# A change to a kernel

A Trainium2 kernel in raw Bass. Each change is traced through the code before it is run; then its result is given, and at the end why.

## The inputs

From the reference program:

~~~python
kernel_name = 'mk_seq_postln_d1_jaxref_r8_d8bcbc'
_drawn_inputs = setup_inputs
def setup_inputs(seed: int=0):
    np.random.seed(seed)
    _w = jnp.asarray
    def _L0_attn_setup():
        import jax, jax.numpy as jnp
        import numpy as np
        NUM_HEADS = 16
        key = jax.random.key(seed)
        ks = jax.random.split(key, 5)
        B, S, D = (2, 256, 128)
        q = jax.random.normal(ks[0], (B, S, D), dtype=jnp.float32)
        k = jax.random.normal(ks[1], (B, S, D), dtype=jnp.float32)
        v = jax.random.normal(ks[2], (B, S, D), dtype=jnp.float32)
        in_w = jax.random.normal(ks[3], (3 * D, D), dtype=jnp.float32) * 0.02
        qkv_bias = jnp.zeros((3 * D,), dtype=jnp.float32)
        out_w = jax.random.normal(ks[4], (D, D), dtype=jnp.float32) * 0.02
        out_b = jnp.zeros((D,), dtype=jnp.float32)
        return {'q': q, 'k': k, 'v': v, 'in_w': in_w, 'qkv_bias': qkv_bias, 'out_w': out_w, 'out_b': out_b}
    _L0_attn_in = _L0_attn_setup()
    def _L0_ffn_setup():
        import jax, jax.numpy as jnp
        import numpy as np
        DIM = 128
        HIDDEN = 384
        SCALE = 1.0 / 127.0
        def _dequant(w_int, dtype):
            return w_int.astype(dtype) * jnp.asarray(SCALE, dtype)
        key = jax.random.key(seed)
        k_x, k_g, k_u, k_d = jax.random.split(key, 4)
        x = jax.random.normal(k_x, (4, 256, DIM), dtype=jnp.float32)
        w_gate = jax.random.randint(k_g, (HIDDEN, DIM), -127, 128, dtype=jnp.int32)
        w_up = jax.random.randint(k_u, (HIDDEN, DIM), -127, 128, dtype=jnp.int32)
        w_down = jax.random.randint(k_d, (DIM, HIDDEN), -127, 128, dtype=jnp.int32)
        return {'x': x, 'w_gate': w_gate, 'w_up': w_up, 'w_down': w_down}
    _L0_ffn_in = _L0_ffn_setup()
    _d = {'L0_attn_q': _L0_attn_in['q'], 'L0_attn_k': _L0_attn_in['k'], 'L0_attn_v': _L0_attn_in['v'], 'L0_attn_in_w': _L0_attn_in['in_w'], 'L0_attn_qkv_bias': _L0_attn_in['qkv_bias'], 'L0_attn_out_w': _L0_attn_in['out_w'], 'L0_attn_out_b': _L0_attn_in['out_b'], 'L0_ffn_w_gate': _L0_ffn_in['w_gate'], 'L0_ffn_w_up': _L0_ffn_in['w_up'], 'L0_ffn_w_down': _L0_ffn_in['w_down']}
    _x0 = _d['L0_attn_q']
    _d['L0_attn_q'] = jax.random.normal(jax.random.fold_in(jax.random.key(seed), 1), (8, 512, 128), dtype=_x0.dtype)
    del _x0
    return _d
def setup_inputs(seed=0):
    import zlib
    import numpy as np
    out = dict(_drawn_inputs(seed))
    spreads = {'L0_attn_qkv_bias': (0.0, 0.1), 'L0_attn_out_b': (0.0, 0.1)}
    factors = {'L0_attn_in_w': 8.0}
    for name, (base, spread) in spreads.items():
        noise = np.random.default_rng([zlib.crc32(name.encode()), seed]).standard_normal(out[name].shape)
        drawn = base * np.exp(spread * noise) if base else spread * noise
        out[name] = jnp.asarray(drawn.astype(out[name].dtype))
    for name, factor in factors.items():
        out[name] = (out[name] * factor).astype(out[name].dtype)
    return out
~~~

## The kernel

This version passes the check below. Parts that the changes do not touch are left out, as marked.

~~~python
from contextlib import ExitStack
import numpy as np
import concourse.bass as bass
from concourse import mybir
ALU = mybir.AluOpType
ACT = mybir.ActivationFunctionType
AX = mybir.AxisListType
F32 = mybir.dt.float32
BF16 = mybir.dt.bfloat16
I32 = mybir.dt.int32
P = 128
H = 16
HD = 8
G = 4
J = H // G
NT = 4
EPS = 1e-5
WEIGHT_SCALE = 1.0 / 127.0
PRODUCTS = 6
ROWS = HD * PRODUCTS
SHIFT_ROW = 96
SCORE_ROWS = 96
BANKS = 3
OROWS = 32
TWO_ONES = float(np.uint32(0x3F803F80).view(np.float32))
def transformer_layer(nc, x, in_w, qkv_bias, out_w, out_b, w_gate, w_up, w_down, out):
    B, S, D = x.shape
    HID = w_gate.shape[0]
    C = HID // P
    assert D == P and S == NT * P and HID == C * P and D == H * HD
    SCALING = float(HD) ** 0.5
    q_scratch = nc.dram_tensor("q_scratch", (B, P, PRODUCTS, S), BF16, kind="Internal").ap()
    k_scratch = nc.dram_tensor("k_scratch", (B, P, PRODUCTS, S), BF16, kind="Internal").ap()
    o_scratch = nc.dram_tensor("o_scratch", (B, H, OROWS, S), F32, kind="Internal").ap()
    r_scratch = nc.dram_tensor("r_scratch", (B, H, S), F32, kind="Internal").ap()
    x_rows = x.rearrange("b (t p) d -> b p t d", p=P)
    out_rows = out.rearrange("b (t p) d -> b p t d", p=P)
    q_stacks = q_scratch.rearrange("b (g j d) c s -> b g (d c) j s", g=G, j=J)
    k_stacks = k_scratch.rearrange("b (g j d) c s -> b g (d c) j s", g=G, j=J)
    with ExitStack() as ctx:
# ... lines 41 to 44 left out
        def sem(name):
            return ctx.enter_context(nc.semaphore(name))
        ident = sb("ident", [P, P])
        in_w_sb = sb("in_w_sb", [P, 3, P])
        out_w_sb = sb("out_w_sb", [P, P])
        w_int = sb("w_int", [P, 3, C, P], I32)
        w_deq = sb("w_deq", [P, 3, C, P])
        wT = sb("wT", [P, 4, P])
        gateT = sb("gateT", [P, C * P])
        upT = sb("upT", [P, C * P])
        downT = sb("downT", [P, C, P])
        bias_col = sb("bias_col", [P, 3])
        bias_q = sb("bias_q", [P, 1])
# ... lines 58 to 63 left out
        xT = sb("xT", [P, S])
        q_full = sb("q_full", [P, S])
        k_full = sb("k_full", [P, S])
        q_rest = sb("q_rest", [P, S])
        k_rest = sb("k_rest", [P, S])
        q_parts = sb("q_parts", [P, 3, S], BF16)
        k_parts = sb("k_parts", [P, 3, S], BF16)
        v_rows = sb("v_rows", [P, NT, P])
        q_stack = sb("q_stack", [P, G, J, S], BF16)
        k_stack = sb("k_stack", [P, G, J, S], BF16)
        v_ones = sb("v_ones", [P, G, NT, J, OROWS])
        neg_max = sb("neg_max", [P, 2, J * NT])
        shift_parts = sb("shift_parts", [J * NT, 2, P], BF16)
        probs = sb("probs", [P, 2, J, S])
        o_raw = sb("o_raw", [P, 2, S])
        oT = sb("oT", [P, S])
        sums = sb("sums", [P, H * S // P])
        recips = sb("recips", [P, H * S // P])
        recip_rows = sb("recip_rows", [P, S])
        oT_norm = sb("oT_norm", [P, S])
# ... lines 84 to 92 left out
        x1T = sb("x1T", [P, S])
        tanh = sb("tanh", [P, S])
        gated = sb("gated", [P, S])
        up_rows = sb("up_rows", [P, S])
        hidden = sb("hidden", [P, C, S])
        result = sb("result", [P, NT, P])
        ps_b = psum("ps_b", [P, BANKS, S])
        ps_a = psum("ps_a", [P, BANKS, S])
        ps_o = psum("ps_o", [P, S])
        ps_m = psum("ps_m", [P, S])
        w_loaded = sem("w_loaded")
        bias_loaded = sem("bias_loaded")
        x_loaded = sem("x_loaded")
        ident_zero = sem("ident_zero")
        ident_made = sem("ident_made")
        stacks_zero = sem("stacks_zero")
        const_made = sem("const_made")
        bias_q_made = sem("bias_q_made")
        w_scaled = sem("w_scaled")
        w_transposed = sem("w_transposed")
        w_ready = sem("w_ready")
        ffn_w_loaded = sem("ffn_w_loaded")
        xT_made = sem("xT_made")
        xT_kept = sem("xT_kept")
        q_made = sem("q_made")
        k_made = sem("k_made")
        q_kept = sem("q_kept")
        k_kept = sem("k_kept")
        q_chain = sem("q_chain")
        k_chain = sem("k_chain")
        v_made = sem("v_made")
        v_kept = sem("v_kept")
        v_filled = sem("v_filled")
        q_stored = sem("q_stored")
        k_stored = sem("k_stored")
        stack_filled = [sem(f"stack_filled{g}") for g in range(G)]
# ... lines 129 to 163 left out
        y2_mv = sem("y2_mv")
        var2_ready = sem("var2_ready")
        rstd2_ready = sem("rstd2_ready")
# ... lines 167 to 172 stand in the diff
            post = not known or i >= 1
            v_ahead = not known or i + 1 <= LAST
            proj = not known or i + 2 <= LAST
            return rest, post, v_ahead, proj
        def since(tile, before):
            if tile >= BANKS or before == 0:
                return BANKS
# ... lines 180 to 185 stand in the diff
            with eng.Fori(2, B - 2) as i:
                batch_round(i)
            batch_round(B - 2)
            batch_round(B - 1)
        block = ctx.enter_context(nc.Block())
        @block.sync
        def _(sp):
            sp.dma_start(x_in[:, :, :], x_rows[0]).then_inc(x_loaded, 16)
            sp.dma_start(in_w_sb[:, :, :], in_w.rearrange("(c p) d -> p c d", p=P)).then_inc(w_loaded, 16)
            sp.dma_start(out_w_sb[:, :], out_w).then_inc(w_loaded, 16)
            sp.dma_start(w_int[:, 0, :, :], w_gate.rearrange("(c p) d -> p c d", p=P)).then_inc(ffn_w_loaded, 16)
            sp.dma_start(w_int[:, 1, :, :], w_up.rearrange("(c p) d -> p c d", p=P)).then_inc(ffn_w_loaded, 16)
            sp.dma_start(w_int[:, 2, :, :], w_down.rearrange("p (c n) -> p c n", c=C)).then_inc(ffn_w_loaded, 16)
            def load_x(n):
# ... lines 200 to 222 stand in the diff
                sp.wait_ge(shift_split, 2 * (G * i + ahead) + 2)
                for c in range(2):
                    row = q_stack[SHIFT_ROW + c:SHIFT_ROW + c + 1, g, :, :].rearrange("o j s -> o (j s)")
                    sp.dma_start(row, shift_parts[:, c, :]).then_inc(shift_filled[g], 16)
            def store_o(i, behind):
                g = G - behind
                sp.wait_ge(o_kept, G * i + g + 1)
                sp.dma_start(o_scratch[i, J * g:J * g + J].rearrange("j r s -> (j r) s"), o_raw[:, g % 2, :]
                             ).then_inc(o_stored[g % 2], 16)
            def normalizer(n):
# ... lines 233 to 241 left out
                sp.dma_start(recip_rows[:, :],
                             r_scratch[n].rearrange("h (o s) -> h o s", o=1).to_broadcast([H, HD, S])
                             ).then_inc(recip_loaded, 16)
            def reload_x(n):
                if not isinstance(n, int) or n >= 1:
# ... lines 247 to 249 left out
                sp.wait_ge(result_made, n + 1)
                sp.dma_start(out_rows[n], result[:, :, :]).then_inc(result_stored, 16)
            load_x(1)
# ... lines 253 to 264 stand in the diff
                    if exists(i, g + 3):
                        if not (isinstance(i, int) and i == 0 and g == 0):
                            sp.wait_ge(b_scored, 16 * (G * i + g))
# ... lines 268 to 274 stand in the diff
                    elif post:
                        store_o(i - 1, 1)
                    if g == 0 and post:
# ... lines 278 to 280 left out
                        store_result(i - 2)
                    if g == 2 and proj:
# ... lines 283 to 288 stand in the diff
            reload_x(LAST)
            store_result(LAST - 1)
            for half in range(2):
                ts = slice(2 * half, 2 * half + 2)
# ... lines 293 to 296 left out
        def _(pe):
            pe.wait_ge(ident_made, 1)
# ... lines 299 to 304 stand in the diff
            def turn_x(n):
                pe.wait_ge(x_loaded, 16 * n + 16)
# ... lines 307 to 321 stand in the diff
                g = ahead % G
                a = 16 * (G * i + ahead) + 4 * t + j
                free = a - since(tile, before) + 1
                if not isinstance(free, int) or free > 0:
                    pe.wait_ge(a_reduced, free)
                pe.matmul(ps_a[:, tile % BANKS, :], q_stack[0:SCORE_ROWS, g, j, t * P:(t + 1) * P],
                          k_stack[0:SCORE_ROWS, g, j, :], start=True, stop=True).then_inc(a_scored, 1)
            def wait_stack(i, ahead):
                pe.wait_ge(stack_filled[ahead % G], 32 * (i + ahead // G) + 32)
            def score_b(i, g, t, j):
                tile = 4 * (NT * g + t) + j
                free = 64 * i + tile - since(tile, 64) + 1
                if not isinstance(free, int) or free > 0:
                    pe.wait_ge(exp_done, free)
                pe.matmul(ps_b[:, tile % BANKS, :], k_stack[:, g, j, t * P:(t + 1) * P], q_stack[:, g, j, :],
                          start=True, stop=True).then_inc(b_scored, 1)
            def weigh_values(i, slot):
                g, t = slot // NT, slot % NT
                pe.wait_ge(exp_done, 4 * (16 * i + slot) + 4)
                if t == 0:
                    pe.wait_ge(v_filled, G * i + g + 1)
                    if not isinstance(i, int) or G * i + g >= 1:
                        pe.wait_ge(o_kept, G * i + g)
                for j in range(J):
                    last = pe.matmul(ps_o[OROWS * j:OROWS * j + OROWS, :], v_ones[:, g, t, j, :],
                                     probs[:, t % 2, j, :], start=(t == 0), stop=(t == NT - 1))
                last.then_inc(pv_done, 1)
            def turn_shift(i, ahead):
                pe.wait_ge(a_reduced, 16 * (G * i + ahead) + 16)
                pe.transpose(ps_m[0:J * NT, 0:P], neg_max[:, ahead % 2, :], ident[:, :]).then_inc(shift_turned, 1)
            def project_out(n):
                pe.wait_ge(o_normed, n + 1)
                for t in range(NT):
                    last = pe.matmul(ps_m[:, t * P:(t + 1) * P], oT_norm[:, t * P:(t + 1) * P], wT[:, 3, :],
                                     start=True, stop=True)
                last.then_inc(out_made, 1)
            def turn_x1(n):
                pe.wait_ge(x1_made, n + 1)
                for t in range(NT):
                    last = pe.transpose(ps_m[:, t * P:(t + 1) * P], x1[:, t, :], ident[:, :])
                last.then_inc(x1T_made, 1)
            def gate(n, c, bank):
                pe.wait_ge(x1T_kept, n + 1)
                pe.matmul(bank, gateT[:, c * P:(c + 1) * P], x1T[:, :], start=True, stop=True
                          ).then_inc(gate_made, 1)
            def up(n, c, bank):
                pe.matmul(bank, upT[:, c * P:(c + 1) * P], x1T[:, :], start=True, stop=True
                          ).then_inc(up_made, 1)
            def down(n, half, bank):
                pe.wait_ge(hidden_done, C * n + C)
                for t in (2 * half, 2 * half + 1):
                    for c in range(C):
                        last = pe.matmul(bank[:, t * P:(t + 1) * P], hidden[:, c, t * P:(t + 1) * P],
# ... lines 375 to 403 stand in the diff
                rest, post, v_ahead, proj = whole(i)
                n = i - 1
                if slot == 0 and rest:
                    split_of(i, 1)
                    down(i - 2, 0, ps_m)
                if slot == 1 and rest:
                    pe.wait_ge(y2_made, 2 * (i - 2) + 1)
                    down(i - 2, 1, ps_m)
                if slot == 2 and v_ahead:
# ... lines 413 to 426 stand in the diff
                    else:
                        split_of(i, 2)
                    project_out(n)
# ... lines 430 to 436 stand in the diff
                if slot == 9 and post:
                    gate(n, 0, ps_m[:, :])
                if slot == 10 and post:
                    pe.wait_ge(gated_done, C * n + 1)
                    up(n, 0, ps_m[:, :])
                if slot == 12 and post:
                    if exists(i, 4):
                        split_of(i, 4)
                    else:
                        pe.wait_ge(up_kept, C * n + 1)
                    gate(n, 1, ps_m[:, :])
                if slot == 13 and post:
                    pe.wait_ge(gated_done, C * n + 2)
                    up(n, 1, ps_m[:, :])
                if slot == 14 and post:
                    pe.wait_ge(up_kept, C * n + 2)
                    gate(n, 2, ps_m[:, :])
                if slot == 15 and post:
                    pe.wait_ge(gated_done, C * n + 3)
# ... lines 456 to 462 stand in the diff
                elif g == 1:
                    if proj:
                        pe.wait_ge(xT_kept, i + 3)
                    elif v_ahead:
                        pe.wait_ge(v_kept, i + 2)
                    else:
                        pe.wait_ge(y2_made, 2 * (i - 1))
                elif g == 2:
                    if proj:
# ... lines 472 to 500 stand in the diff
            rounds(pe, batch_round)
            weigh_values(LAST, G * NT - 1)
            pe.wait_ge(up_kept, C * LAST)
            down(LAST - 1, 0, ps_m)
            pe.wait_ge(y2_made, 2 * (LAST - 1) + 1)
            down(LAST - 1, 1, ps_m)
# ... lines 507 to 510 left out
            for c in range(C):
                gate(LAST, c, ps_b[:, c, :])
                up(LAST, c, ps_a[:, c, :])
            pe.wait_ge(o_kept, G * B)
            for half, bank in enumerate((ps_o, ps_m)):
                down(LAST, half, bank)
        @block.scalar
        def _(act):
            with nc.allow_non_contiguous_dma(reason="a bias per partition, 384 numbers once"):
                act.dma_start(bias_col[:, :], qkv_bias.rearrange("(c p) -> p c", p=P)).then_inc(bias_loaded, 16)
            bias_2d = qkv_bias.rearrange("(a n) -> a n", a=1)
            act.dma_start(v_bias[:, :], bias_2d[:, 2 * P:3 * P].to_broadcast([P, P])).then_inc(bias_loaded, 16)
            act.dma_start(o_bias[:, :], out_b.rearrange("(a n) -> a n", a=1).to_broadcast([P, P])
                          ).then_inc(bias_loaded, 16)
            def keep_weights(w, dst, src):
                act.wait_ge(w_transposed, w + 1)
                act.copy(dst, src).then_inc(w_ready, 1)
            def keep_xT(n):
                act.wait_ge(xT_made, n + 1)
# ... lines 530 to 555 stand in the diff
                if j == 0 and (not isinstance(s, int) or s >= 2):
                    act.wait_ge(pv_done, s - 1)
                act.activation(probs[:, slot % 2, j, :], ps_b[:, (4 * slot + j) % BANKS, :], ACT.Exp
                               ).then_inc(exp_done, 1)
            def keep_o(i, g):
                act.wait_ge(pv_done, NT * (G * i + g) + NT)
                if not isinstance(i, int) or G * i + g >= 2:
                    act.wait_ge(o_stored[g % 2], 16 * (2 * i + g // 2))
                act.copy(o_raw[:, g % 2, :], ps_o[:, :]).then_inc(o_kept, 1)
            def keep_x1T(n):
                act.wait_ge(x1T_made, n + 1)
                act.copy(x1T[:, :], ps_m[:, :]).then_inc(x1T_kept, 1)
            def gate_tanh(n, c):
                act.wait_ge(gate_made, C * n + c + 1)
                if not isinstance(n, int) or C * n + c >= 1:
                    act.wait_ge(gated_done, C * n + c)
                act.activation(tanh[:, :], ps_m[:, :], ACT.Tanh, scale=0.5).then_inc(tanh_done, 1)
            def keep_up(n, c):
                act.wait_ge(up_made, C * n + c + 1)
                if not isinstance(n, int) or C * n + c >= 1:
# ... lines 576 to 594 stand in the diff
                    g, t = slot // NT, slot % NT
                    exponentials(i, slot, 0)
# ... lines 597 to 609 stand in the diff
                        gate_tanh(i - 1, (10, 13, 15).index(slot))
                    if post and slot in (11, 14):
# ... lines 612 to 616 left out
                    elif t == 0 and (not isinstance(i, int) or i > 0):
# ... lines 618 to 623 left out
            for c in range(C):
                act.wait_ge(gate_made, C * LAST + c + 1)
# ... lines 626 to 638 stand in the diff
                dve.wait_ge(chain, 3 * n + 1)
                dve.tensor_copy(parts[:, 1, :], rest[:, :]).then_inc(chain, 1)
                dve.wait_ge(chain, 3 * n + 2)
                dve.tensor_tensor(parts[:, 2, :], rest[:, :], parts[:, 1, :], ALU.subtract).then_inc(chain, 1)
            def maxima(i, ahead, t, j, tile):
                a = 16 * (G * i + ahead) + 4 * t + j
                dve.wait_ge(a_scored, a + 1)
                dve.tensor_reduce(neg_max[:, ahead % 2, NT * j + t:NT * j + t + 1], ps_a[:, tile % BANKS, :],
                                  AX.X, ALU.max, negate=True).then_inc(a_reduced, 1)
            def split_shift(i, ahead):
                u = G * i + ahead
                dve.wait_ge(shift_turned, u + 1)
                if not isinstance(i, int) or u >= 1:
# ... lines 652 to 654 left out
                dve.tensor_copy(shift_parts[:, 0, :], ps_m[0:J * NT, 0:P]).then_inc(shift_split, 1)
                dve.wait_ge(shift_split, 2 * u + 1)
                dve.tensor_tensor(shift_parts[:, 1, :], ps_m[0:J * NT, 0:P], shift_parts[:, 0, :],
                                  ALU.subtract).then_inc(shift_split, 1)
            def reciprocals(n):
                dve.wait_ge(o_loaded, 32 * n + 32)
                if not isinstance(n, int) or n >= 1:
                    dve.wait_ge(recip_stored, 16 * n)
                dve.reciprocal(recips[:, :], sums[:, :]).then_inc(recip_done, 1)
            def moments(y, ts, done):
                for t in ts:
                    last = dve.bn_stats(stats[:, t, :], y[:, t, :])
                last.then_inc(done, 1)
            def aggregate(ts, aggregated):
                for t in ts:
                    last = dve.bn_aggr(mean_var[:, t, :], stats[:, t, :])
                last.then_inc(aggregated, 1)
            def normalize(dst, y, ts, done):
                for t in ts:
                    last = dve.tensor_scalar(dst[:, t, :], y[:, t, :], mean_var[:, t, 0:1], rstd[:, t:t + 1],
                                             ALU.subtract, ALU.mult)
                last.then_inc(done, 1)
            def residual_1(n):
                dve.wait_ge(out_made, n + 1)
                dve.wait_ge(x_bias_added, n + 1)
                dve.tensor_tensor(y1[:, :, :], ps_m[:, :].rearrange("p (t n) -> p t n", t=NT),
                                  x_biased[:, :, :], ALU.add).then_inc(y1_made, 1)
            def gate_product(n, c, t, bank, out):
                dve.wait_ge(tanh_done, C * n + c + 1)
                if not isinstance(n, int) or C * n + c >= 1:
                    dve.wait_ge(hidden_done, C * n + c)
                dve.scalar_tensor_tensor(out=out, in0=t, scalar=1.0, in1=bank, op0=ALU.add, op1=ALU.mult
                                         ).then_inc(gated_done, 1)
            def residual_2(n, half, bank):
                dve.wait_ge(down_made, 2 * n + half + 1)
                ts = slice(2 * half, 2 * half + 2)
                dve.tensor_tensor(y2[:, ts, :], bank[:, 2 * half * P:2 * (half + 1) * P]
                                  .rearrange("p (t n) -> p t n", t=2), x1[:, ts, :], ALU.add
                                  ).then_inc(y2_made, 1)
            def finish_rows(n):
                dve.wait_ge(rstd2_ready, n + 1)
# ... lines 696 to 715 stand in the diff
                        residual_2(i - 2, 1, ps_m)
                        dve.wait_ge(y2_made, 2 * (i - 1))
# ... lines 718 to 721 left out
                    if slot == 6 and post:
                        residual_1(i - 1)
                    if slot == 7 and post:
                        dve.wait_ge(y1_stats, i)
# ... lines 726 to 752 stand in the diff
                residual_2(n, half, ps_m)
            dve.wait_ge(y2_made, 2 * LAST)
# ... lines 755 to 766 left out
            for c in range(C):
                gate_product(LAST, c, probs[:, 0, c, :], ps_b[:, c, :], probs[:, 1, c, :])
# ... lines 769 to 771 left out
                dve.tensor_tensor(hidden[:, c, :], probs[:, 1, c, :], ps_a[:, c, :], ALU.mult
                                  ).then_inc(hidden_done, 1)
            dve.wait_ge(result_stored, 16 * LAST)
            for half, bank in enumerate((ps_o, ps_m)):
                ts = (2 * half, 2 * half + 1)
                residual_2(LAST, half, bank)
# ... lines 778 to 784 left out
        def _(pool):
            pool.memset(ident[:, :], 0.0).then_inc(ident_zero, 1)
# ... lines 787 to 798 stand in the diff
                pool.wait_ge(kept, 2 * n + 2)
                pool.tensor_tensor(rest[:, :], full[:, :], parts[:, 0, :], ALU.subtract).then_inc(chain, 1)
                pool.wait_ge(chain, 3 * n + 1)
                pool.tensor_tensor(parts[:, 1, :], rest[:, :], one[:, :].to_broadcast([P, S]), ALU.mult
                                   ).then_inc(chain, 1)
                pool.wait_ge(chain, 3 * n + 2)
                pool.tensor_tensor(parts[:, 2, :], rest[:, :], parts[:, 1, :], ALU.subtract).then_inc(chain, 1)
            def lay_values(i, ahead):
                g = ahead % G
                cols = slice(J * HD * g, J * HD * (g + 1))
                pool.wait_ge(v_kept, i + ahead // G + 1)
                pool.tensor_tensor(v_ones[:, g, :, :, 0:HD],
                                   v_rows[:, :, cols].rearrange("p t (j d) -> p t j d", j=J),
                                   v_bias[:, cols].rearrange("p (o j d) -> p o j d", o=1, j=J)
                                   .to_broadcast([P, NT, J, HD]), ALU.add).then_inc(v_filled, 1)
            def add_out_bias(n):
                pool.wait_ge(x_reloaded, 16 * n + 16)
                if not isinstance(n, int) or n >= 1:
                    pool.wait_ge(y1_made, n)
                pool.tensor_tensor(x_biased[:, :, :], x_again[:, :, :],
                                   o_bias[:, :].rearrange("p (o n) -> p o n", o=1).to_broadcast([P, NT, P]),
                                   ALU.add).then_inc(x_bias_added, 1)
            def divide_o(n):
                pool.wait_ge(recip_loaded, 16 * n + 16)
                pool.wait_ge(o_loaded, 32 * n + 32)
                if not isinstance(n, int) or n >= 1:
                    pool.wait_ge(out_made, n)
                pool.tensor_tensor(oT_norm[:, :], oT[:, :], recip_rows[:, :], ALU.mult).then_inc(o_normed, 1)
# ... lines 827 to 831 left out
            def multiply_up(n, c):
                pool.wait_ge(gated_done, C * n + c + 1)
                pool.wait_ge(up_kept, C * n + c + 1)
                if c == 0 and (not isinstance(n, int) or n >= 1):
                    pool.wait_ge(down_made, 2 * n)
# ... lines 837 to 842 stand in the diff
                    if g == 0 and rest:
                        multiply_up(i - 2, 2)
                    if exists(i, g + 3):
                        if not (isinstance(i, int) and i == 0 and g == 0):
# ... lines 847 to 850 left out
                    if g == 0 and post:
                        add_out_bias(i - 1)
                    if g == 1:
                        if post:
                            divide_o(i - 1)
                        if proj:
                            split_parts(i + 2, q_full, q_rest, q_parts, q_kept, q_chain)
                        if post:
                            inverse_deviation(i - 1, y1_mv, var1_ready, rstd1_ready)
                    if g == 2 and proj:
                        split_parts(i + 2, k_full, k_rest, k_parts, k_kept, k_chain)
                    if g == 2 and post:
                        multiply_up(i - 1, 0)
                    if g == 3 and post:
# ... lines 865 to 891 left out
~~~

## The check

Each version is built for the chip and then run in the instruction-level simulator with its race detector on. The run must end, and the outputs must be finite and agree with the reference within bounds. A version can fail by a data race, a semaphore race, a deadlock, NaN or inf, wrong values, a read of memory that it has not written, or a refusal by the build. The simulator fills memory that was never written with NaN and refuses most reads of bytes that still belong to an earlier tile.

## Change 1, to the kernel above

~~~diff
--- before.py
+++ after.py
@@ -167,6 +167,8 @@
         result_made = sem("result_made")
         result_stored = sem("result_stored")
         LAST = B - 1
+        EARLY = 21
+        CATCH_UP = 2 * 16 + 16 * G - EARLY - 16 * G
         def whole(i):
             known = isinstance(i, int)
             rest = not known or i >= 2
@@ -180,6 +182,16 @@
             return min(n for n in range(tile + 1, tile + before + 1) if (before + tile - n) % BANKS == tile % BANKS)
         def exists(i, unit_ahead):
             return not isinstance(i, int) or G * i + unit_ahead < G * B
+        def tiles_of(i, slot, j):
+            if isinstance(i, int) and i == 0:
+                extra = min(max(slot - 3, 0), CATCH_UP)
+                first = EARLY + 4 * slot + j + extra
+                count = 2 if j == J - 1 and 3 <= slot < 3 + CATCH_UP else 1
+                return [(a // 16, a // 4 % 4, a % 4, a) for a in range(first, first + count)]
+            ahead = slot // NT + 2
+            return [(ahead, slot % NT, j, 4 * slot + j)] if exists(i, ahead) else []
+        def turn_slot(i, g):
+            return (3, 7, 10, 14)[g] if isinstance(i, int) and i == 0 else NT * g
         def rounds(eng, batch_round):
             batch_round(0)
             batch_round(1)
@@ -200,23 +212,34 @@
                 sp.wait_ge(xT_made, n)
                 sp.dma_start(x_in[:, :, :], x_rows[n]).then_inc(x_loaded, 16)
             def store_q(n):
-                sp.wait_ge(q_chain, 3 * n + 3)
-                sp.dma_start(q_scratch[n, :, 0:3, :], q_parts[:, 0:3, :]).then_inc(q_stored, 16)
-                sp.dma_start(q_scratch[n, :, 3:5, :], q_parts[:, 0:2, :]).then_inc(q_stored, 16)
-                sp.dma_start(q_scratch[n, :, 5:6, :], q_parts[:, 0:1, :]).then_inc(q_stored, 16)
+                groups = ((5, 6), (3, 5), (0, 3)) if isinstance(n, int) else ((0, 3), (3, 5), (5, 6))
+                for c, end in groups:
+                    if not isinstance(n, int):
+                        if c == 0:
+                            sp.wait_ge(q_chain, 3 * n + 3)
+                    elif c == 5:
+                        sp.wait_ge(q_kept, 2 * n + 2)
+                    else:
+                        sp.wait_ge(q_chain, 3 * n + end - c)
+                    sp.dma_start(q_scratch[n, :, c:end, :], q_parts[:, 0:end - c, :]).then_inc(q_stored, 16)
             def store_k(n):
-                sp.wait_ge(k_chain, 3 * n + 3)
-                sp.dma_start(k_scratch[n, :, 0:3, :], k_parts[:, 0:1, :].to_broadcast([P, 3, S])
-                             ).then_inc(k_stored, 16)
-                sp.dma_start(k_scratch[n, :, 3:5, :], k_parts[:, 1:2, :].to_broadcast([P, 2, S])
-                             ).then_inc(k_stored, 16)
-                sp.dma_start(k_scratch[n, :, 5:6, :], k_parts[:, 2:3, :]).then_inc(k_stored, 16)
+                for part, c, end in ((0, 0, 3), (1, 3, 5), (2, 5, 6)):
+                    if not isinstance(n, int):
+                        if part == 0:
+                            sp.wait_ge(k_chain, 3 * n + 3)
+                    elif part == 0:
+                        sp.wait_ge(k_kept, 2 * n + 2)
+                    else:
+                        sp.wait_ge(k_chain, 3 * n + 1 + part)
+                    sp.dma_start(k_scratch[n, :, c:end, :],
+                                 k_parts[:, part:part + 1, :].to_broadcast([P, end - c, S])).then_inc(k_stored, 16)
             def fill_stacks(i, ahead):
                 n, g = i + ahead // G, ahead % G
                 if g == 0 or isinstance(i, int):
                     sp.wait_ge(q_stored, 48 * n + 48)
+                sp.dma_start(q_stack[0:ROWS, g, :, :], q_stacks[n, g]).then_inc(stack_filled[g], 16)
+                if g == 0 or isinstance(i, int):
                     sp.wait_ge(k_stored, 48 * n + 48)
-                sp.dma_start(q_stack[0:ROWS, g, :, :], q_stacks[n, g]).then_inc(stack_filled[g], 16)
                 sp.dma_start(k_stack[0:ROWS, g, :, :], k_stacks[n, g]).then_inc(stack_filled[g], 16)
             def fill_shift(i, ahead):
                 g = ahead % G
@@ -253,12 +276,13 @@
             store_q(0)
             store_k(0)
             sp.wait_ge(stacks_zero, 3)
-            for ahead in range(2):
-                fill_stacks(0, ahead)
+            fill_stacks(0, 0)
+            sp.wait_ge(stacks_zero, 6)
+            fill_stacks(0, 1)
             fill_stacks(0, 2)
-            fill_shift(0, 0)
             store_q(1)
             store_k(1)
+            fill_shift(0, 0)
             def batch_round(i):
                 rest, post, v_ahead, proj = whole(i)
                 for g in range(G):
@@ -268,7 +292,8 @@
                         fill_stacks(i, g + 3)
                     if g == 0 and proj:
                         load_x(i + 2)
-                    if exists(i, g + 1):
+                    late = turn_slot(i, g) > NT * g
+                    if exists(i, g + 1) and not late:
                         fill_shift(i, g + 1)
                     if g > 0:
                         store_o(i, G - g + 1)
@@ -283,6 +308,8 @@
                         store_q(i + 2)
                     if g == 3 and proj:
                         store_k(i + 2)
+                    if exists(i, g + 1) and late:
+                        fill_shift(i, g + 1)
             rounds(sp, batch_round)
             store_o(LAST, 1)
             normalizer(LAST)
@@ -299,6 +326,8 @@
             def turn_ffn_weights():
                 for w in range(3):
                     pe.wait_ge(w_scaled, w + 1)
+                    if w == 0:
+                        pe.wait_ge(w_ready, 2)
                     for c in range(C):
                         last = pe.transpose(ps_b[:, w, c * P:(c + 1) * P], w_deq[:, w, c, :], ident[:, :])
                     last.then_inc(w_transposed, 1)
@@ -307,15 +336,14 @@
                 for t in range(NT):
                     last = pe.transpose(ps_m[:, t * P:(t + 1) * P], x_in[:, t, :], ident[:, :])
                 last.then_inc(xT_made, 1)
-            def project_q(n):
+            def project_q(n, bank):
                 pe.wait_ge(xT_kept, n + 1)
-                pe.matmul(ps_m[:, :], wT[:, 0, :], xT[:, :], start=True, stop=True).then_inc(q_made, 1)
-            def project_k(n):
-                pe.wait_ge(q_kept, 2 * n + 2)
-                pe.matmul(ps_m[:, :], wT[:, 1, :], xT[:, :], start=True, stop=True).then_inc(k_made, 1)
-            def project_v():
+                pe.matmul(bank, wT[:, 0, :], xT[:, :], start=True, stop=True).then_inc(q_made, 1)
+            def project_k(n, bank):
+                pe.matmul(bank, wT[:, 1, :], xT[:, :], start=True, stop=True).then_inc(k_made, 1)
+            def project_v(bank):
                 for t in range(NT):
-                    last = pe.matmul(ps_m[:, t * P:(t + 1) * P], xT[:, t * P:(t + 1) * P], wT[:, 2, :],
+                    last = pe.matmul(bank[:, t * P:(t + 1) * P], xT[:, t * P:(t + 1) * P], wT[:, 2, :],
                                      start=True, stop=True)
                 last.then_inc(v_made, 1)
             def score_a(i, ahead, t, j, tile, before):
@@ -375,29 +403,32 @@
                                          downT[:, c, :], start=(c == 0), stop=(c == C - 1))
                 last.then_inc(down_made, 1)
             turn_x(0)
+            pe.wait_ge(w_loaded, 16)
+            for c in range(2):
+                last = pe.transpose(ps_b[:, 0, c * P:(c + 1) * P], in_w_sb[:, c, :], ident[:, :])
+            last.then_inc(w_transposed, 1)
             pe.wait_ge(w_loaded, 32)
-            for c in range(3):
-                pe.transpose(ps_b[:, 0, c * P:(c + 1) * P], in_w_sb[:, c, :], ident[:, :])
-            pe.transpose(ps_b[:, 0, 3 * P:4 * P], out_w_sb[:, :], ident[:, :]).then_inc(w_transposed, 1)
+            pe.transpose(ps_b[:, 1, 0:P], in_w_sb[:, 2, :], ident[:, :])
+            pe.transpose(ps_b[:, 1, P:2 * P], out_w_sb[:, :], ident[:, :]).then_inc(w_transposed, 1)
             pe.wait_ge(w_ready, 1)
-            project_q(0)
-            project_k(0)
-            pe.wait_ge(k_kept, 2)
-            project_v()
+            project_q(0, ps_a[:, 0, :])
+            project_k(0, ps_a[:, 1, :])
+            turn_x(1)
+            pe.wait_ge(w_ready, 2)
+            project_v(ps_a[:, 2, :])
+            project_q(1, ps_o[:, :])
+            project_k(1, ps_m[:, :])
             turn_ffn_weights()
             pe.wait_ge(v_kept, 1)
-            turn_x(1)
-            project_q(1)
-            project_k(1)
-            for ahead in range(2):
-                wait_stack(0, ahead)
-                for t in range(NT):
-                    for j in range(J):
-                        score_a(0, ahead, t, j, 16 * ahead + 4 * t + j, 0)
-                if ahead == 0:
+            for a in range(EARLY):
+                if a % 16 == 0:
+                    wait_stack(0, a // 16)
+                score_a(0, a // 16, a // 4 % 4, a % 4, a, 0)
+                if a == 16:
                     pe.wait_ge(k_kept, 4)
                     turn_shift(0, 0)
-            pe.wait_ge(w_ready, 4)
+            pe.wait_ge(w_ready, 5)
+            pe.wait_ge(q_kept, 4)
             def split_of(i, ahead):
                 pe.wait_ge(shift_split, 2 * (G * i + ahead) + 2)
             def misc(i, slot):
@@ -413,14 +444,17 @@
                     if rest:
                         pe.wait_ge(y2_made, 2 * (i - 1))
                     else:
-                        split_of(i, 1)
-                    project_v()
+                        split_of(i, 1 if post else 0)
+                    project_v(ps_m)
                 if slot == 3 and proj:
                     pe.wait_ge(v_kept, i + 2)
+                    if not post:
+                        split_of(i, 1)
                     turn_x(i + 2)
                 if slot == 4 and proj:
-                    split_of(i, 2)
-                    project_q(i + 2)
+                    if post:
+                        split_of(i, 2)
+                    project_q(i + 2, ps_m[:, :])
                 if slot == 5 and post:
                     if proj:
                         pe.wait_ge(q_kept, 2 * (i + 2) + 2)
@@ -430,7 +464,9 @@
                 if slot == 6 and proj:
                     if post:
                         pe.wait_ge(y1_made, i)
-                    project_k(i + 2)
+                    else:
+                        pe.wait_ge(q_kept, 2 * (i + 2) + 2)
+                    project_k(i + 2, ps_m[:, :])
                 if slot == 8 and post:
                     split_of(i, 3)
                     turn_x1(n)
@@ -456,7 +492,14 @@
                     up(n, 2, ps_m[:, :])
             def free_for_shift(i, g):
                 rest, post, v_ahead, proj = whole(i)
-                if g == 0:
+                if not post:
+                    if g == 0:
+                        pe.wait_ge(v_kept, i + 2)
+                    elif g == 1:
+                        pe.wait_ge(k_kept, 2 * (i + 2) + 2)
+                    else:
+                        split_of(i, g)
+                elif g == 0:
                     split_of(i, 0)
                     if rest:
                         pe.wait_ge(up_kept, C * (i - 2) + C)
@@ -472,29 +515,26 @@
                         pe.wait_ge(k_kept, 2 * (i + 2) + 2)
                     else:
                         pe.wait_ge(y1_made, i)
-                elif post:
+                else:
                     pe.wait_ge(up_kept, C * (i - 1) + 1)
-                else:
-                    split_of(i, 3)
             def batch_round(i):
-                before = 2 * 16 if isinstance(i, int) and i == 0 else 64
+                before = {0: 0, 1: 6 * 16}.get(i, 64) if isinstance(i, int) else 64
                 for slot in range(G * NT):
                     g, t = slot // NT, slot % NT
-                    ahead = g + 2
                     if t == 0:
                         pe.wait_ge(shift_filled[g], 32 * i + 32)
-                        if exists(i, ahead):
-                            wait_stack(i, ahead)
                     for j in range(J):
-                        if exists(i, ahead):
-                            score_a(i, ahead, t, j, 4 * slot + j, before)
+                        for ahead, query, head, tile in tiles_of(i, slot, j):
+                            if query == 0 and head == 0:
+                                wait_stack(i, ahead)
+                            score_a(i, ahead, query, head, tile, before)
                         score_b(i, g, t, j)
                         if j == 1:
                             if slot > 0:
                                 weigh_values(i, slot - 1)
                             elif not isinstance(i, int) or i > 0:
                                 weigh_values(i - 1, G * NT - 1)
-                            if t == 0 and exists(i, g + 1):
+                            if slot == turn_slot(i, g) and exists(i, g + 1):
                                 free_for_shift(i, g)
                                 turn_shift(i, g + 1)
                     misc(i, slot)
@@ -530,26 +570,26 @@
                 if not isinstance(n, int) or n >= 1:
                     act.wait_ge(v_made, n)
                 act.copy(xT[:, :], ps_m[:, :]).then_inc(xT_kept, 1)
-            def keep_q(n):
+            def keep_q(n, bank):
                 act.wait_ge(q_made, n + 1)
                 if not isinstance(n, int) or n >= 1:
                     act.wait_ge(q_stored, 48 * n)
-                act.activation(q_full[:, :], ps_m[:, :], ACT.Identity, bias=bias_q[:, :], scale=1.0 / SCALING
+                act.activation(q_full[:, :], bank, ACT.Identity, bias=bias_q[:, :], scale=1.0 / SCALING
                                ).then_inc(q_kept, 1)
-                act.activation(q_parts[:, 0, :], ps_m[:, :], ACT.Identity, bias=bias_q[:, :], scale=1.0 / SCALING
+                act.activation(q_parts[:, 0, :], bank, ACT.Identity, bias=bias_q[:, :], scale=1.0 / SCALING
                                ).then_inc(q_kept, 1)
-            def keep_k(n):
+            def keep_k(n, bank):
                 act.wait_ge(k_made, n + 1)
                 if not isinstance(n, int) or n >= 1:
                     act.wait_ge(k_stored, 48 * n)
-                act.activation(k_full[:, :], ps_m[:, :], ACT.Identity, bias=bias_col[:, 1:2]).then_inc(k_kept, 1)
-                act.activation(k_parts[:, 0, :], ps_m[:, :], ACT.Identity, bias=bias_col[:, 1:2]
+                act.activation(k_full[:, :], bank, ACT.Identity, bias=bias_col[:, 1:2]).then_inc(k_kept, 1)
+                act.activation(k_parts[:, 0, :], bank, ACT.Identity, bias=bias_col[:, 1:2]
                                ).then_inc(k_kept, 1)
-            def keep_v(n):
+            def keep_v(n, bank):
                 act.wait_ge(v_made, n + 1)
                 if not isinstance(n, int) or n >= 1:
                     act.wait_ge(v_filled, G * n)
-                act.copy(v_rows[:, :, :].rearrange("p t n -> p (t n)"), ps_m[:, :]).then_inc(v_kept, 1)
+                act.copy(v_rows[:, :, :].rearrange("p t n -> p (t n)"), bank).then_inc(v_kept, 1)
             def exponentials(i, slot, j):
                 s = 16 * i + slot
                 act.wait_ge(b_scored, 4 * s + j + 1)
@@ -576,19 +616,20 @@
                     act.wait_ge(hidden_done, C * n + c)
                 act.copy(up_rows[:, :], ps_m[:, :]).then_inc(up_kept, 1)
             keep_xT(0)
-            keep_weights(0, wT[:, :, :].rearrange("p c n -> p (c n)"), ps_b[:, 0, :])
+            keep_weights(0, wT[:, 0:2, :].rearrange("p c n -> p (c n)"), ps_b[:, 0, 0:2 * P])
             act.wait_ge(bias_loaded, 48)
             act.mul(bias_q[:, :], bias_col[:, 0:1], 1.0 / SCALING).then_inc(bias_q_made, 1)
+            keep_weights(1, wT[:, 2:4, :].rearrange("p c n -> p (c n)"), ps_b[:, 1, 0:2 * P])
             act.wait_ge(bias_q_made, 1)
-            keep_q(0)
-            keep_k(0)
-            keep_v(0)
-            keep_weights(1, gateT[:, :], ps_b[:, 0, 0:C * P])
-            keep_weights(2, upT[:, :], ps_b[:, 1, 0:C * P])
-            keep_weights(3, downT[:, :, :].rearrange("p c n -> p (c n)"), ps_b[:, 2, 0:C * P])
+            keep_q(0, ps_a[:, 0, :])
+            keep_k(0, ps_a[:, 1, :])
+            keep_v(0, ps_a[:, 2, :])
             keep_xT(1)
-            keep_q(1)
-            keep_k(1)
+            keep_q(1, ps_o[:, :])
+            keep_k(1, ps_m[:, :])
+            keep_weights(2, gateT[:, :], ps_b[:, 0, 0:C * P])
+            keep_weights(3, upT[:, :], ps_b[:, 1, 0:C * P])
+            keep_weights(4, downT[:, :, :].rearrange("p c n -> p (c n)"), ps_b[:, 2, 0:C * P])
             def batch_round(i):
                 rest, post, v_ahead, proj = whole(i)
                 for slot in range(G * NT):
@@ -597,13 +638,13 @@
                     if rest and slot == 0:
                         keep_up(i - 2, 2)
                     if v_ahead and slot == 3:
-                        keep_v(i + 1)
+                        keep_v(i + 1, ps_m[:, :])
                     if proj and slot == 4:
                         keep_xT(i + 2)
                     if proj and slot == 5:
-                        keep_q(i + 2)
+                        keep_q(i + 2, ps_m[:, :])
                     if proj and slot == 7:
-                        keep_k(i + 2)
+                        keep_k(i + 2, ps_m[:, :])
                     if post and slot == 9:
                         keep_x1T(i - 1)
                     if post and slot in (10, 13, 15):
@@ -626,13 +667,9 @@
                 act.activation(probs[:, 0, c, :], ps_b[:, c, :], ACT.Tanh, scale=0.5).then_inc(tanh_done, 1)
         @block.vector
         def _(dve):
-            words = [t[:, :, :, :].rearrange("p g j s -> p (g j s)").bitcast(F32) for t in (q_stack, k_stack)]
-            dve.memset(words[0], 0.0).then_inc(stacks_zero, 1)
-            dve.memset(words[1][96:128], TWO_ONES).then_inc(stacks_zero, 1)
-            dve.wait_ge(ffn_w_loaded, 48)
-            for w, scale in enumerate((WEIGHT_SCALE, WEIGHT_SCALE, 0.5 * WEIGHT_SCALE)):
-                dve.tensor_scalar(w_deq[:, w, :, :], w_int[:, w, :, :], scale, None, ALU.mult
-                                  ).then_inc(w_scaled, 1)
+            dve.memset(q_stack[:, 0, :, :].rearrange("p j s -> p (j s)").bitcast(F32), 0.0).then_inc(stacks_zero, 1)
+            dve.memset(k_stack[96:128, 0, :, :].rearrange("p j s -> p (j s)").bitcast(F32), TWO_ONES
+                       ).then_inc(stacks_zero, 1)
             def split_parts(n, full, rest, parts, kept, chain):
                 dve.wait_ge(kept, 2 * n + 2)
                 dve.tensor_tensor(rest[:, :], full[:, :], parts[:, 0, :], ALU.subtract).then_inc(chain, 1)
@@ -696,20 +733,23 @@
                 if not isinstance(n, int) or n >= 1:
                     dve.wait_ge(result_stored, 16 * n)
                 normalize(result, y2, range(NT), result_made)
-            for n in range(2):
-                split_parts(n, q_full, q_rest, q_parts, q_kept, q_chain)
-                split_parts(n, k_full, k_rest, k_parts, k_kept, k_chain)
-            for ahead in range(2):
-                for t in range(NT):
-                    for j in range(J):
-                        maxima(0, ahead, t, j, 16 * ahead + 4 * t + j)
-                if ahead == 0:
+            split_parts(0, q_full, q_rest, q_parts, q_kept, q_chain)
+            split_parts(0, k_full, k_rest, k_parts, k_kept, k_chain)
+            dve.wait_ge(ffn_w_loaded, 48)
+            for w, scale in enumerate((WEIGHT_SCALE, WEIGHT_SCALE, 0.5 * WEIGHT_SCALE)):
+                dve.tensor_scalar(w_deq[:, w, :, :], w_int[:, w, :, :], scale, None, ALU.mult
+                                  ).then_inc(w_scaled, 1)
+            for a in range(EARLY):
+                maxima(0, a // 16, a // 4 % 4, a % 4, a)
+                if a == 16:
                     split_shift(0, 0)
             def batch_round(i):
                 rest, post, v_ahead, proj = whole(i)
                 for slot in range(G * NT):
                     g, t = slot // NT, slot % NT
-                    ahead = g + 2
+                    def take(j):
+                        for ahead, query, head, tile in tiles_of(i, slot, j):
+                            maxima(i, ahead, query, head, tile)
                     if slot == 1 and rest:
                         residual_2(i - 2, 0, ps_m)
                     if slot == 2 and rest:
@@ -726,27 +766,23 @@
                     if slot == 8 and post:
                         dve.wait_ge(rstd1_ready, i)
                         normalize(x1, y1, range(NT), x1_made)
-                    if exists(i, ahead):
-                        maxima(i, ahead, t, 0, 4 * slot)
+                    take(0)
                     if slot == 2 and rest:
                         aggregate(range(NT), y2_mv)
                     if slot == 7 and post:
                         aggregate(range(NT), y1_mv)
-                    if exists(i, ahead):
-                        maxima(i, ahead, t, 1, 4 * slot + 1)
-                    if t == 0 and exists(i, g + 1):
+                    take(1)
+                    if slot == turn_slot(i, g) and exists(i, g + 1):
                         split_shift(i, g + 1)
                     if slot == 2 and post:
                         reciprocals(i - 1)
                     if slot in (10, 13, 15) and post:
                         gate_product(i - 1, (10, 13, 15).index(slot), tanh[:, :], ps_m[:, :], gated[:, :])
-                    if exists(i, ahead):
-                        maxima(i, ahead, t, 2, 4 * slot + 2)
+                    take(2)
                     if slot == 6 and post:
                         dve.wait_ge(y1_made, i)
                         moments(y1, range(NT), y1_stats)
-                    if exists(i, ahead):
-                        maxima(i, ahead, t, 3, 4 * slot + 3)
+                    take(3)
             rounds(dve, batch_round)
             n = LAST - 1
             for half in range(2):
@@ -787,12 +823,18 @@
             pool.wait_ge(ident_zero, 1)
             pool.affine_select(out=ident[:, :], in_=ident[:, :], compare_op=ALU.not_equal, fill=1.0, base=0,
                                pattern=[[-1, P]], channel_multiplier=1).then_inc(ident_made, 1)
-            pool.memset(k_stack[0:96, :, :, :].rearrange("p g j s -> p (g j s)").bitcast(F32), 0.0
+            pool.memset(k_stack[0:96, 0, :, :].rearrange("p j s -> p (j s)").bitcast(F32), 0.0
                         ).then_inc(stacks_zero, 1)
             pool.memset(v_ones[:, :, :, :, :], 1.0).then_inc(const_made, 1)
             pool.memset(minus_half[:, :], -0.5).then_inc(const_made, 1)
             pool.memset(eps[:, :], EPS).then_inc(const_made, 1)
             pool.memset(one[:, :], 1.0).then_inc(const_made, 1)
+            for rows, stack, word in ((slice(0, 96), k_stack, 0.0), (slice(0, P), q_stack, 0.0),
+                                      (slice(96, P), k_stack, TWO_ONES)):
+                if word:
+                    pool.wait_ge(stacks_zero, 5)
+                pool.memset(stack[rows, 1:G, :, :].rearrange("p g j s -> p (g j s)").bitcast(F32), word
+                            ).then_inc(stacks_zero, 1)
             pool.wait_ge(const_made, 4)
             pool.wait_ge(bias_loaded, 48)
             def split_parts(n, full, rest, parts, kept, chain):
@@ -837,6 +879,8 @@
                 pool.tensor_tensor(hidden[:, c, :], gated[:, :], up_rows[:, :], ALU.mult).then_inc(hidden_done, 1)
             for ahead in range(3):
                 lay_values(0, ahead)
+            split_parts(1, q_full, q_rest, q_parts, q_kept, q_chain)
+            split_parts(1, k_full, k_rest, k_parts, k_kept, k_chain)
             def batch_round(i):
                 rest, post, v_ahead, proj = whole(i)
                 for g in range(G):
~~~

### Trace

1. The diff in order.
- `EARLY = 21`, `CATCH_UP` = 32+64-21-64 = 11. New `tiles_of` and `turn_slot`.
- SP: `store_q`/`store_k` are split by part, the `fill_stacks` waits move, `stacks_zero` is waited at 3 and then 6, and round 0 gets late `fill_shift` calls.
- PE prologue: projections go to ps_a, ps_o and ps_m. The first two weight transposes wait for `w_loaded` 16 instead of 32, and the four together use ps_b banks 0 and 1. `w_ready` now ends at 5.
- PE rounds: round 0 walks tiles by absolute number, with new `free_for_shift` branches.
- ACT: banks become parameters, and weights are kept in five steps.
- DVE: group 0 memsets only, `split_parts` for batch 0 only, 21 early maxima.
- Pool: the other memsets, and `split_parts` for batch 1.

2. Tile walk. Round 0 slot 0 j 0 gives a=21. Slot 3 j 3 gives 36 and 37, and slot 4 j 0 gives 21+16+1=38. Slot 13 j 3 gives 86 and 87, and slot 14 j 0 gives 88. Slot 15 j 3 gives 95. So 0..95 appear once each, with no gap. With `before` 0, `since` returns 3 and the wait is `a_reduced` ≥ a-2, so tile a-3 of the same bank is reduced. Round 1 has `before` 96: tile 0 (a=96) gets n=3, which is tile 93, bank 0. Round 2 has `before` 64: n=1, and tile 63 is bank 0. The banks agree throughout.

3. Could `neg_max[:, ahead % 2, :]` be overwritten before it is transposed? Unit 2 starts at a=32 (slot 2), after `split_shift(0, 0)` in the prologue. Unit 3 starts at 48 (slot 6), and the DVE passed `split_shift(0, 1)` at slot 3. Unit 4 starts at 64 (slot 9, turn at slot 7), and unit 5 at 80 (slot 12, turn at slot 10). Unit 6 begins in round 1, after the turn at slot 14. The needed `a_reduced` counts of 32, 48, 64 and 80 lie below the 35, 55, 70 and 90 tiles issued by those slots. DVE queue order plus `shift_turned` closes it.

4. Does the late `fill_shift` deadlock? SP blocks at the end of g=0 on `shift_split` 4, produced at slot 3. PE reaches slot 3 with only `shift_filled[0]` and stacks 0 to 2. At slot 3 it needs `v_kept` 2, which ACT gives after exponential 12, scored at j=0. Stack 3 (a=48, slot 6) is issued at g=0 without a score wait. Stack 4 is needed at slot 9 and issued after `b_scored` 16. Stack 5 is needed at slot 12 and issued after 32. `store_o` for g=0 needs slot 4, whose `shift_filled[1]` was issued just before. `store_q(2)` and `store_k(2)` need Pool work of g=1 and g=2, fed by ACT slots 5 and 7. No cycle shows in the printed lines.

5. Split stores. Part 0 waits `q_kept` 2n+2, parts 0:2 wait `q_chain` 3n+2, and all three wait 3n+3. For k, part 1 waits 3n+2 and part 2 waits 3n+3. Each count matches its producer. Can Pool's batch 1 `q_chain` increments mix with the DVE's three? Pool first waits `q_kept` 4; `keep_q(1)` waits `q_stored` 48, whose stores followed `q_chain` 3. The two writers are ordered, and `k_chain` likewise.

6. PSUM in the prologue. `project_q(0)` waits `xT_kept` 1, so ps_m is free for `turn_x(1)`. `keep_xT(1)` waits `v_made` 1 before replacing xT. `project_k(1, ps_m)` follows the `xT_kept` 2 wait inside `project_q(1)`. The FFN transposes wait `w_ready` 2, so ps_b banks 0 and 1 are read out. `score_a` tile 0 follows `v_kept` 1, behind the ACT reads of ps_a. `turn_shift(0, 0)` follows `k_kept` 4, and ps_o is protected by `q_kept` 4. All are ordered.

7. `stacks_zero`. Pool increments for k group 0, then k groups 1..3, then q groups 1..3, and only the last memset has `pool.wait_ge(stacks_zero, 5)`. SP waits 3 before `fill_stacks(0, 0)`. Can Pool alone supply 3? Numerically yes. SP, however, has already waited `q_chain` 3, produced by DVE work queued behind both DVE memsets on a strict FIFO. With those two counted, the third must come from Pool. The group 0 bytes look ordered indirectly. The later wait for 6 needs every increment.

8. `w_loaded`. SP issues `in_w_sb[:, :, :]` with `.then_inc(w_loaded, 16)` and at once `out_w_sb[:, :]` with `.then_inc(w_loaded, 16)`. No wait stands between them. PE now does `pe.wait_ge(w_loaded, 16)` and transposes `in_w_sb[:, c, :]` for c 0 and 1. The old wait was 32, the sum of both. Which increments can make 16? Each DMA posts its count piecewise, one per SDMA engine: 8 from in_w and 8 from out_w reach 16, as do 15 and 1, while part of in_w_sb is still in flight. The Trainium skill's DMA page states this hazard for two DMAs in flight sharing one semaphore, and says completion is not FIFO per issuing engine.

9. Does another wait cover in_w? Before it PE has `ident_made` 1 and `x_loaded` 16 through `turn_x(0)`. The x DMA was issued earlier on SP and carries its own semaphore, so it says nothing about in_w. The 32 wait comes only after the two transposes. Nothing closes this one. Either data DMA may be the one counted, so the wait can be met by different increments; the consequence would be an unordered read of in_w_sb.

10. Remaining places. `w_ready` ends at 5 with five `keep_weights` calls. Pool's `one` follows `const_made` 4. The memset operands are SBUF F32 views with starts at partitions 0 and 96, and no space grows.

11. Weighing. The walk, banks, shift turns and store splits hold. The first fault met is at the start of PE's work: `wait_ge(w_loaded, 16)` on a semaphore fed by two concurrent DMAs. The forecast is a semaphore race. The remaining doubt is whether the checker treats same-queue DMAs as completing in order.

Verdict before the run: it fails with a semaphore race (chance of passing: 19 in 100).

### Result

The version failed with a semaphore race.

~~~text
SemaphoreRace: PE (I-524) waits for semaphore $100 w_loaded >= 16, which can be met by SP (I-53) (incremented it to 16) and also by SP (I-54) (incremented it to 32): on hardware the wait may pass after either.
~~~

## Trying a fix

Steps 8 and 9 found it: I-53 and I-54 are the in_w and out_w loads raising `w_loaded` to 16 and 32, and PE's I-524 waits for 16. Each load needs its own semaphore. The later memsets of `stacks_zero` are counted apart too.

~~~diff
--- before.py
+++ after.py
@@ -102,4 +102,5 @@
         ps_m = psum("ps_m", [P, S])
         w_loaded = sem("w_loaded")
+        out_w_loaded = sem("out_w_loaded")
         bias_loaded = sem("bias_loaded")
         x_loaded = sem("x_loaded")
@@ -107,4 +108,5 @@
         ident_made = sem("ident_made")
         stacks_zero = sem("stacks_zero")
+        later_stacks_zero = sem("later_stacks_zero")
         const_made = sem("const_made")
         bias_q_made = sem("bias_q_made")
@@ -205,5 +207,5 @@
             sp.dma_start(x_in[:, :, :], x_rows[0]).then_inc(x_loaded, 16)
             sp.dma_start(in_w_sb[:, :, :], in_w.rearrange("(c p) d -> p c d", p=P)).then_inc(w_loaded, 16)
-            sp.dma_start(out_w_sb[:, :], out_w).then_inc(w_loaded, 16)
+            sp.dma_start(out_w_sb[:, :], out_w).then_inc(out_w_loaded, 16)
             sp.dma_start(w_int[:, 0, :, :], w_gate.rearrange("(c p) d -> p c d", p=P)).then_inc(ffn_w_loaded, 16)
             sp.dma_start(w_int[:, 1, :, :], w_up.rearrange("(c p) d -> p c d", p=P)).then_inc(ffn_w_loaded, 16)
@@ -278,5 +280,5 @@
             sp.wait_ge(stacks_zero, 3)
             fill_stacks(0, 0)
-            sp.wait_ge(stacks_zero, 6)
+            sp.wait_ge(later_stacks_zero, 3)
             fill_stacks(0, 1)
             fill_stacks(0, 2)
@@ -408,5 +410,5 @@
                 last = pe.transpose(ps_b[:, 0, c * P:(c + 1) * P], in_w_sb[:, c, :], ident[:, :])
             last.then_inc(w_transposed, 1)
-            pe.wait_ge(w_loaded, 32)
+            pe.wait_ge(out_w_loaded, 16)
             pe.transpose(ps_b[:, 1, 0:P], in_w_sb[:, 2, :], ident[:, :])
             pe.transpose(ps_b[:, 1, P:2 * P], out_w_sb[:, :], ident[:, :]).then_inc(w_transposed, 1)
@@ -833,7 +835,8 @@
                                       (slice(96, P), k_stack, TWO_ONES)):
                 if word:
-                    pool.wait_ge(stacks_zero, 5)
+                    pool.wait_ge(stacks_zero, 3)
+                    pool.wait_ge(later_stacks_zero, 2)
                 pool.memset(stack[rows, 1:G, :, :].rearrange("p g j s -> p (g j s)").bitcast(F32), word
-                            ).then_inc(stacks_zero, 1)
+                            ).then_inc(later_stacks_zero, 1)
             pool.wait_ge(const_made, 4)
             pool.wait_ge(bias_loaded, 48)
~~~

`w_loaded` now receives only the 16 of in_w, and `out_w_loaded` only the 16 of out_w. `stacks_zero` ends at its awaited 3, and `later_stacks_zero` at 3, with Pool waiting for 2 before its last memset. Neither new wait can form a cycle, since the memsets it awaits come earlier. Two semaphores are added. The main doubt is a second race or a wrong order in round 0 that the first message hid, possibly on left-out lines. Chance of passing: 85 in 100.

The patched version failed with a data race.

~~~text
RaceCondition: Serialization hazard (Pool instruction with Q7 core 0 writing SBUF partitions 96-111 then Pool instruction with Q7 core 6 writing SBUF partitions 96-111): the earlier instruction is Pool instruction #15 and engine Pool is only synchronized with Pool instructions through #14 when the current instruction issues; two Q7 cores both reading, or both writing, the same 16 SBUF partitions at the same time can corrupt data and hang the Pool engine (seen on trn2 hardware). Make the Pool engine wait for the earlier instruction's completion before it issues the current one.
Earlier instruction:
I-5538 :  PL Memset wait:S[later_stacks_zero]>=2 out=[dt.float32@k_stack_set+394240:[[4096, 32], [1, 3072]]] mode=Const constant=1065369472  update:S[later_stacks_zero]++1
Current instruction:
[cut]
~~~

### A second try, on top of the first

The first race is gone; this hazard was hidden behind it. I-5538, Pool #15, is the change's last memset, on `stack[rows, 1:G, :, :]` with rows from 96. Q7 cores are counted from the operand's start partition, so core 0 writes 96-111. The current instruction is cut. It is likely `lay_values(0, 0)`, whose output starts at partition 0, giving core 6 the same partitions. `later_stacks_zero` 2 covers only Pool's work through #14; `const_made`, `bias_loaded` and `v_kept` do not await #15. The `word` iteration brought this in; the former Pool memsets began at 0. Pool must wait for count 3. One wait after the loop covers every later instruction; the other printed Pool operands start at 0, and the existing waits cover the entry side.

~~~diff
--- before.py
+++ after.py
@@ -839,4 +839,5 @@
                 pool.memset(stack[rows, 1:G, :, :].rearrange("p g j s -> p (g j s)").bitcast(F32), word
                             ).then_inc(later_stacks_zero, 1)
+            pool.wait_ge(later_stacks_zero, 3)
             pool.wait_ge(const_made, 4)
             pool.wait_ge(bias_loaded, 48)
~~~

Count 3 is reached only when the memset from partition 96 completes, so Pool issues no later compute instruction while core 0 still writes 96-111. Pool itself supplies all three increments, and the last memset waits only for earlier memsets, so no cycle arises and no count changes. What remains is a further fault in round 0 or the prologue that this early stop hid; the trace and the wait counts show none. Chance of passing: 84 in 100.

The patched version passed the check.

The run confirms that separate load semaphores and the added Pool wait together pass the check; the patched version was not run on a chip. Both faults are cured. The early transposes of `in_w_sb` stay, and Pool gives up the overlap of its last memset with its next work. The `stacks_zero` split was not tested alone. The reading of the second message's current instruction as `lay_values(0, 0)` is a guess, but the patch does not rest on it.

## Why change 1 failed

The first rule is that of the Trainium skill's DMA page: each engine posts its own part of a DMA's 16, so DMAs in flight together need a semaphore each, unless the wait is for the sum of them all. On a chip, `in_w_sb` could be read partly stale. Before the change, the wait for 32, the sum of both loads, stood before all of these transposes.

The second rule is for Pool. The skill's GPSIMD page says that consecutive Pool instructions are no barrier between Q7 cores. The cores of a Pool compute instruction are counted from its operand's start partition, so a start at 96 followed by a start at 0 whose operand reaches partition 96 puts two cores on the same 16 partitions, which is a hazard when both read or both write them, even where the bytes differ. That hazard is real on trn2. Before the change the `TWO_ONES` rows were set by `dve.memset`, so the printed Pool operands all started at partition 0.

The trace in hindsight. Steps 8 and 9 decided the first failure, and they hold. The first result settles the doubt in step 11: the checker does not treat two DMAs of one queue as completing in order.

The `stacks_zero` wait of step 7 was never named by a message. SP's data order holds there through `q_chain` 3, as the step says. The increments of Pool's memsets of k and q groups 1 to 3 follow that of its k group 0 memset on the same engine, and SP already knows the two of the DVE, so the wait for 3 can be completed only by the group 0 memset. The patched version counts them apart, so what the checker would have said is not known.

Step 10 noted the memset starts at partitions 0 and 96 but did not ask which Q7 cores they use, and the second fault lay there. The wait for 5 guarded only the entry to the last memset; nothing guarded its exit. Step 4 speaks only for printed lines, as some waits are left out.

To carry over. When a change lowers a wait so that work starts after the first of several DMAs, check whether those DMAs share the semaphore while in flight together. A partial sum identifies none of them, even when one engine issued them in order. When work moves to Pool with an operand that starts at another partition, check for a completion wait both before and after it.
